# A change to a kernel

A Trainium2 kernel in Tile. Each change is traced through the code before it is run; then its result is given, and at the end why.

## The inputs

The reference program's inputs, by name, type and shape:

~~~text
L0_attn_x: float32 [4, 512, 128]
L0_attn_Wq: float32 [128, 128]
L0_attn_Wk: float32 [128, 128]
L0_attn_Wv: float32 [128, 128]
L0_attn_Wp: float32 [128, 128]
L0_attn_bp: float32 [128]
L0_attn_conv_w: float32 [128, 3]
L0_attn_conv_b: float32 [128]
L0_ffn_Wqkv: float32 [6, 128, 3072]
L0_ffn_q_scale: float32 [6, 64]
L0_ffn_k_scale: float32 [6, 64]
L0_ffn_Wo: float32 [6, 1024, 128]
L0_ffn_ln_g: float32 [6, 128]
L0_ffn_ln_b: float32 [6, 128]
L0_ffn_W1: float32 [6, 128, 682]
L0_ffn_b1: float32 [6, 682]
L0_ffn_W2: float32 [6, 341, 128]
L0_ffn_b2: float32 [6, 128]
L1_attn_Wq: float32 [128, 128]
L1_attn_Wk: float32 [128, 128]
L1_attn_Wv: float32 [128, 128]
L1_attn_Wo: float32 [128, 128]
L1_attn_alibi_slopes: float32 [16]
L1_attn_power: float32 [1]
L1_ffn_w_gate: int32 [384, 128]
L1_ffn_w_up: int32 [384, 128]
L1_ffn_w_down: int32 [128, 384]
~~~

## The kernel

This version passes the check below. Parts that the changes do not touch are left out, as marked.

~~~python
from contextlib import ExitStack
import concourse.bass as bass
import concourse.tile as tile
from concourse import mybir
from concourse.masks import make_identity
from concourse._compat import with_exitstack
F32 = mybir.dt.float32
I32 = mybir.dt.int32
BF16 = mybir.dt.bfloat16
AF = mybir.ActivationFunctionType
ALU = mybir.AluOpType
AX = mybir.AxisListType
PSUM = bass.MemoryType.PSUM
P = 128
NB, S, D = 4, 512, 128
DEPTH = 6
H0, DH0 = 16, 64
INNER = H0 * DH0
DIN = int(D * 4 * 2 / 3)
HCH = ((0, 128), (128, 128), (256, DIN - 256))
WIN = 32
KW = 2 * WIN
H1, DH1 = 16, 8
VA = DH1 + 1
HID = 384
@with_exitstack
def sandwich(ctx: ExitStack, tc: tile.TileContext, a: dict, out: bass.AP):
    nc = tc.nc
    const = ctx.enter_context(tc.tile_pool(name="const", bufs=1))
    stream = ctx.enter_context(tc.tile_pool(name="stream", bufs=1))
    ident = const.tile([P, P], F32, name="ident")
    make_identity(nc, ident)
    mean_w = const.tile([P, P], F32, name="mean_w")
    nc.vector.memset(mean_w, 1.0 / D)
    eps = const.tile([P, 1], F32, name="eps")
    nc.vector.memset(eps, 1e-5)
    def load(pool, name, src, dtype=F32, **kw):
        t = pool.tile(list(src.shape), dtype, name=name, **kw)
        nc.sync.dma_start(out=t, in_=src)
        return t
    cent = load(const, "cent", a["cent"])
    x = [stream.tile([P, S], F32, name=f"x{b}") for b in range(NB)]
    for b in range(NB):
        nc.sync.dma_start(out=x[b], in_=a["x"][:, b * S : (b + 1) * S])
    SETS = {
# ... lines 46 to 48 left out
    NOSYNC = mybir.DependencyInfo(mybir.DependencyClass.NoSync, mybir.DependencyReason.DATA)
    phase = {"set": None, "load": None, "used": [], "kept": False}
    def table_act(out, in_, func, **kw):
        if SETS[func] != phase["set"]:
            load_set = nc.scalar.preload_act_table_set(SETS[func])
            for name in () if phase["kept"] else phase["used"]:
                tc.add_manual_dep(load_set.ins, name, NOSYNC, reason="table phase")
            phase.update(set=SETS[func], load=load_set.ins.name, used=[])
        done = nc.scalar.activation(out, in_, func, **kw)
        if not phase["kept"]:
            tc.add_manual_dep(done.ins, phase["load"], NOSYNC, reason="table phase")
        phase["used"].append(done.ins.name)
    def layernorm(work, mm, src, tag="ln_xc"):
        pm = mm.tile([P, S], F32, tag="mm", name="ln_pm")
        nc.tensor.matmul(pm, lhsT=mean_w, rhs=src, start=True, stop=True)
        xc = work.tile([P, S], F32, tag=tag, name="ln_xc")
        nc.vector.tensor_tensor(xc, src, pm, ALU.subtract)
        sd = work.tile([P, S], F32, tag="ln_sd", name="ln_sd")
        nc.scalar.activation(sd, xc, AF.Square)
        pv = mm.tile([P, S], F32, tag="mm", name="ln_pv")
        nc.tensor.matmul(pv, lhsT=mean_w, rhs=sd, start=True, stop=True)
        table_act(sd, pv, AF.Ln, bias=eps)
        table_act(sd, sd, AF.Exp, scale=-0.5)
        return xc, sd
    def add_normed(work, mm, xb, y, tag="ln_xc"):
        xc, r = layernorm(work, mm, y, tag)
        nc.vector.tensor_tensor(xc, xc, r, ALU.mult)
        nc.gpsimd.tensor_tensor(xb, xb, xc, ALU.add)
    stack = ctx.enter_context(ExitStack())
    cp = stack.enter_context(tc.tile_pool(name="f0c", bufs=1))
    wp = stack.enter_context(tc.tile_pool(name="f0w", bufs=2))
    ws = {}
    def loaded(i, n, src, **kw):
        ws[i][n] = load(wp, f"{n}_{i}", src, tag=n, **kw)
    def load_qkv(i, hf, n):
        if n == 0:
            ws.setdefault(i, {})["qkv", hf] = wp.tile(
                [P, 3 * S], F32, tag=f"wqkv{hf}", name=f"wqkv{hf}_{i}"
            )
        at = slice(n * S, (n + 1) * S)
        nc.sync.dma_start(out=ws[i]["qkv", hf][:, at], in_=a["f0_wqkv"][i, hf][:, at])
    def rotary(i, n):
        tab = ws[i][f"tab{n}"]
        nc.gpsimd.tensor_tensor(
            tab, tab, ws[i]["qks"][:, n].unsqueeze(1).unsqueeze(1).to_broadcast([P, 4, 2, DH0]),
            ALU.mult,
        )
    halves = (
        (slice(0, 64), slice(WIN, WIN + S)), (slice(64, P), slice(WIN + 1, WIN + S + 1))
    )
    cur = slice(WIN, WIN + S)
    z = [cp.tile([P, WIN + S + 1], F32, name=f"z{b}") for b in range(NB)]
    with tc.tile_pool(name="a0w", bufs=1) as awp, tc.tile_pool(name="a0", bufs=4) as work, \
            tc.tile_pool(name="a0mm", bufs=8, space=PSUM) as mm:
        wq = load(awp, "wq", a["a0_wq"])
        wkv = load(awp, "wkv", a["a0_wkv"])
        par = load(awp, "par", a["a0_par"])
# ... lines 106 to 119 left out
        mask = cp.tile([P, 2, 4 * KW], BF16, name="mask")
        nc.gpsimd.tensor_copy(mask, mask_f)
        identb = cp.tile([P, P], BF16, name="identb")
        nc.gpsimd.tensor_copy(identb, ident)
        mean_c = cp.tile([P, 1], F32, name="mean_c")
        nc.gpsimd.memset(mean_c, 1.0 / D)
        mhalf = cp.tile([P, 4], F32, name="mhalf")
# ... lines 127 to 129 left out
        def bank():
            return mm.tile([P, S], F32, tag="mm", name="pm")
        def tile_of(n, tag=None):
            return work.tile([P, S], F32, tag=tag or n, name=n)
        def spread(pc):
            sd = tile_of("sd")
            nc.scalar.activation(sd, pc, AF.Square)
            yield
            pv = bank()
            nc.tensor.matmul(pv, lhsT=mean_w, rhs=sd, start=True, stop=True)
            table_act(sd, pv, AF.Ln, bias=eps)
            table_act(sd, sd, AF.Exp, scale=-0.5)
            yield
            return sd
        def linear(b):
# ... lines 145 to 163 left out
            qT, kt = tile_of("qT"), work.tile([P, 4, D], F32, name="kt")
            eq, ek = tile_of("eq"), work.tile([P, 4, D], F32, name="ek")
            nc.vector.tensor_scalar_min(eq, pq, 0.0)
            table_act(eq, eq, AF.Exp)
            vt = work.tile([P, 4, D + 1], F32, name="vt")
# ... lines 169 to 175 left out
            for h, pk in enumerate(pkv):
# ... lines 177 to 179 left out
                )
            nc.vector.scalar_tensor_tensor(qT, pq, 0.0, eq, ALU.max, ALU.add)
            loc = tile_of("loc")
            nc.scalar.activation(loc, xn, AF.Identity, bias=cb, scale=cw[:, 1:2])
            yield
            pst = bank()
# ... lines 186 to 190 left out
            kv = work.tile([P, D], F32, name="kv")
            nc.vector.tensor_tensor(kv, headmask, pst[:, 0:D], ALU.mult)
            ks = work.tile([P, D], F32, name="ks")
            nc.vector.tensor_scalar(ks, headmask, pst[:, D : D + 1], None, ALU.mult)
            yield
            pden = bank()
            nc.tensor.matmul(pden, lhsT=ks, rhs=qT, start=True, stop=True)
            pnum = bank()
            nc.tensor.matmul(pnum, lhsT=kv, rhs=qT, start=True, stop=True)
            den = tile_of("den", "eq")
            nc.vector.tensor_scalar_max(den, pden, 1e-6)
            table_act(den, den, AF.Ln)
            table_act(den, den, AF.Exp, scale=-1.0)
            nc.vector.scalar_tensor_tensor(
                loc[:, 1:S], xn[:, 0 : S - 1], cw[:, 0:1], loc[:, 1:S], ALU.mult, ALU.add
            )
            nc.vector.scalar_tensor_tensor(
                loc[:, 0 : S - 1], xn[:, 1:S], cw[:, 2:3], loc[:, 0 : S - 1], ALU.mult, ALU.add
            )
            yield
            nc.vector.tensor_tensor(den, den, pnum, ALU.mult)
            nc.gpsimd.tensor_tensor(loc, loc, den, ALU.add)
            yield
            po = bank()
            nc.tensor.matmul(po, lhsT=wo, rhs=loc, start=True, stop=True)
            y = tile_of("y", "qT")
            nc.scalar.activation(y, po, AF.Identity, bias=bp)
            yield
            pc = bank()
            nc.tensor.matmul(pc, lhsT=cent, rhs=y, start=True, stop=True)
            r = yield from spread(pc)
            nc.vector.tensor_tensor(y, pc, r, ALU.mult)
            nc.vector.tensor_tensor(x[b], x[b], y, ALU.add)
            yield
            pc = bank()
            nc.tensor.matmul(pc, lhsT=cent, rhs=x[b], start=True, stop=True)
            r = yield from spread(pc)
            for rows, cols in halves:
                nc.vector.tensor_tensor(z[b][rows, cols], pc[rows, :], r[rows, :], ALU.mult)
        phase["kept"] = True
        with tc.manual_schedule():
            going = [linear(b) for b in range(NB)]
            while going:
                going = [g for g in going if next(g, going) is not going]
        phase["kept"] = False
    with tc.tile_pool(name="f0", bufs=2) as work, \
            tc.tile_pool(name="f0mm", bufs=3, space=PSUM) as mm, \
            tc.tile_pool(name="f0sc", bufs=1, space=PSUM) as scp, \
            tc.tile_pool(name="f0py", bufs=1, space=PSUM) as pyp, \
            tc.tile_pool(name="f0av", bufs=1, space=PSUM) as avp:
        def bias_late(i):
            w = ws[i]
            pb = mm.tile([P, S], F32, tag="mm", name="pb")
            for k in range(6):
                h0, m = HCH[k % 3]
                nc.tensor.matmul(
                    pb[:m, k : k + 1],
                    lhsT=w["w1"][:, (k // 3) * DIN + h0 : (k // 3) * DIN + h0 + m],
                    rhs=w["par"][:, 5:6], start=True, stop=True,
                )
            w["bias"] = bias = wp.tile([P, 6], F32, tag="bias", bufs=1, name=f"bias_{i}")
            for c, m in ((0, P), (1, P), (2, HCH[2][1])):
                nc.vector.tensor_tensor(
                    bias[:m, c::3], pb[:m, c:6:3], w["par"][:m, 7 + c : 13 : 3], ALU.add
                )
        steps = [(i, b, hf) for i in range(DEPTH) for b in range(NB) for hf in range(2)]
        LAST = 4 * len(steps)
        proj = {}
        def project(k, j):
            i, b, hf = steps[k]
            n, t = divmod(j, 4)
            if j == 0:
                proj[k] = {
                    "ss": work.tile([P, 2, 4, 8], F32, name="ss"), "r": {}, "sq": {}, "t12": {}
                }
            pp = mm.tile([P, S], F32, tag="mm", name="pp")
            nc.tensor.matmul(
                pp, lhsT=z[b][:, WIN + t * P : WIN + (t + 1) * P],
                rhs=ws[i]["qkv", hf][:, n * S : (n + 1) * S], start=True, stop=True,
            )
            proj[k]["pp"] = pp
        def rotate(k, j):
            i = steps[k][0]
            o, (n, t) = proj[k], divmod(j, 4)
            t12 = o["t12"][j] = work.tile([P, 2, 8, DH0], F32, name="t12")
            nc.vector.tensor_tensor(
                t12,
                o["pp"].rearrange("p (h d) -> p h d", d=DH0).unsqueeze(1)
                .to_broadcast([P, 2, 8, DH0]),
                ws[i][f"tab{n}"][:, t].unsqueeze(2).to_broadcast([P, 2, 8, DH0]),
                ALU.mult,
            )
            sq = o["sq"][j] = work.tile([P, S], F32, tag="ln_sd", name="sq")
            nc.scalar.activation(sq, o["pp"], AF.Square)
        def rotated(k, j):
            o, (n, t) = proj[k], divmod(j, 4)
            r = o["r"][j] = work.tile(
                [P, 8, 2, 32], F32, tag=("rq", "rk")[n], bufs=(5, 6)[n], name="r"
            )
            t12 = o["t12"].pop(j)
            t1 = t12[:, 0].rearrange("p h (s d) -> p h s d", d=32)
            t2 = t12[:, 1].rearrange("p h (s d) -> p h s d", d=32)
            nc.gpsimd.tensor_tensor(r, t1, t2[:, :, ::-1, :], ALU.add)
        def squared(k, j):
            o, (n, t) = proj[k], divmod(j, 4)
            nc.vector.tensor_reduce(
                o["ss"][:, n, t, :], o["sq"].pop(j).rearrange("p (h d) -> p h d", d=DH0), AX.X,
                ALU.add,
            )
        def norms(k):
            o = proj[k]
            rn = o["rn"] = work.tile([P, 2, 4, 8], F32, bufs=3, name="rn")
            nc.vector.tensor_scalar_max(o["ss"], o["ss"], 1e-24)
            table_act(rn, o["ss"], AF.Ln)
            table_act(rn, rn, AF.Exp, scale=-0.5)
        def refined(k):
            o, flat = proj[k], "p n t h -> p (n t h)"
            y, ss = o["rn"].rearrange(flat), o["ss"].rearrange(flat)
            tn = work.tile([P, 2 * 4 * 8], F32, name="tn")
            nc.vector.scalar_tensor_tensor(tn, y, -0.5, y, ALU.mult, ALU.mult)
            nc.vector.tensor_tensor(tn, tn, ss, ALU.mult)
            nc.vector.scalar_tensor_tensor(y, tn, 1.5, y, ALU.add, ALU.mult)
        def normed(k, t):
            o = proj[k]
            v = o["r"][4 + t].rearrange("p h s d -> p h (s d)")
            nc.gpsimd.tensor_tensor(
                v, v, o["rn"][:, 1, t].unsqueeze(2).to_broadcast([P, 8, DH0]), ALU.mult
            )
        def turn_k(k, t):
            o = proj[k]
            if t == 0:
                o["kT"] = work.tile([P, 4, WIN + S], F32, name="kT")
                nc.gpsimd.memset(o["kT"][:, :, 0:WIN], 0.0)
            flat = o["r"].pop(4 + t).rearrange("p h s d -> p (h s d)")
            tp = mm.tile([P, 4, P], F32, tag="mm", name="tp")
            for p in range(4):
                nc.tensor.transpose(tp[:, p, :], flat[:, p * P : (p + 1) * P], ident)
            nc.scalar.copy(o["kT"][:, :, WIN + t * P : WIN + (t + 1) * P], tp)
        def flip_q(k, t):
            o = proj[k]
            if t == 0:
                o["qb"] = work.tile([P, 4, 4, 4, 32], F32, name="qb")
            nc.vector.transpose(
                o["qb"][:, :, :, t, :].rearrange("p f a q -> p a f q"),
                o["r"].pop(t).rearrange("p h s d -> p (h s) d").rearrange(
                    "p (a f) d -> p a f d", f=4
                ),
            )
        def place_q(k, n):
            o = proj[k]
            if n == 0:
                o["qT"] = work.tile([P, 4, 4, 4, 32], F32, name="qT")
            for f in range(4):
                nc.sync.dma_start(
                    out=o["qT"][32 * f : 32 * f + 32, n], in_=o["qb"][32 * n : 32 * n + 32, f]
                )
        def value(k, t):
            i, b, hf = steps[k]
            o = proj[k]
            if t == 0:
                o["vn"] = work.tile([P, 4, S], F32, name="vn")
            pv = mm.tile([P, S], F32, tag="mm", name="pv")
            nc.tensor.matmul(
                pv, lhsT=z[b][:, WIN + t * P : WIN + (t + 1) * P],
                rhs=ws[i]["qkv", hf][:, 2 * S :], start=True, stop=True,
            )
            nc.scalar.copy(o["vn"][:, t, :], pv)
            if t == 3:
                vn = o["vn"]
                ve = work.tile([P, 4, S], F32, name="ve")
                nc.sync.dma_start(out=ve[32:P], in_=vn[0:96])
                nc.sync.dma_start(out=ve[0:32, 1:4], in_=vn[96:P, 0:3])
                nc.sync.dma_start(out=ve[0:32, 0], in_=vn[96:P, 3])
                o["vs"] = (ve, vn)
        def score(k, p):
            o = proj[k]
            sc = scp.tile([P, 2, S], F32, tag="sc", name="sc")
            scores = o["sc"] = sc[:, :, 0 : 4 * KW].rearrange("p e (j k) -> p e j k", k=KW)
            for w in range(4):
                for e in range(2):
                    rows = slice(64 * e, 64 * e + 64)
                    nc.tensor.matmul(
                        sc[32 * w : 32 * w + 32, e, 0 : 4 * KW],
                        lhsT=identb[rows, 64 * e : 64 * e + 32], rhs=mask[rows, int(w == 0)],
                        start=True, stop=False, skip_group_check=True,
                    )
            for j in range(4):
                for w in range(4):
                    q0 = j * P + w * WIN
                    for e in range(2):
                        rows = slice(64 * e, 64 * e + 64)
                        nc.tensor.matmul(
                            scores[32 * w : 32 * w + 32, e, j, :],
                            lhsT=o["qT"][rows, w, p, j, :],
                            rhs=o["kT"][rows, p, q0 : q0 + KW],
                            start=False, stop=True, skip_group_check=True,
                        )
            top = o["top"] = work.tile([P, 2, 4], F32, name="top")
            nc.vector.tensor_reduce(top, scores, AX.X, ALU.max, negate=True)
            o["rq"] = o["rn"][:, 0, :, 2 * p : 2 * p + 2]
            nc.vector.tensor_tensor(top, top, o["rq"].rearrange("p j e -> p e j"), ALU.mult)
            o["pr"] = work.tile([P, 2, 4, KW], F32, name="pr")
            o["den"] = work.tile([P, 2, 4], F32, name="den")
        def exponentials(k, e):
            o = proj[k]
            for j in range(4):
                table_act(
                    o["pr"][:, e, j, :], o["sc"][:, e, j, :], AF.Exp,
                    bias=o["top"][:, e, j : j + 1], scale=o["rq"][:, j, e : e + 1],
                    accum_out=o["den"][:, e, j : j + 1],
                )
        def normalise(k):
            o = proj[k]
            nc.vector.reciprocal(o["den"], o["den"])
            nc.gpsimd.tensor_tensor(
                o["pr"], o["pr"], o["den"].unsqueeze(3).to_broadcast([P, 2, 4, KW]), ALU.mult
            )
            return o["pr"]
        def by_key(pr):
            blocks = work.tile([P, 2, 8, 32], F32, name="blocks")
            nc.vector.transpose(
                blocks.rearrange("p b n q -> p n b q"),
                pr.rearrange("p e j (b q) -> p (e j) b q", q=32),
            )
            pT = work.tile([P, 2, 8, 32], F32, name="pT")
            for h in (0, 64):
                even, odd = slice(h, h + 32), slice(h + 32, h + 64)
                nc.sync.dma_start(out=pT[odd, 0], in_=blocks[even, 1])
                nc.sync.dma_start(out=pT[even, 1], in_=blocks[odd, 0])
            return pT, blocks
        def in_place(pT, blocks):
            for h in (0, 64):
                even, odd = slice(h, h + 32), slice(h + 32, h + 64)
                nc.gpsimd.tensor_copy(pT[even, 0], blocks[even, 0])
                nc.gpsimd.tensor_copy(pT[odd, 1], blocks[odd, 1])
        def weighted(k, p, pT):
            vs = proj[k]["vs"]
            av = avp.tile([P, 2, S], F32, name="av")
            for j in range(4):
                for c in range(2):
                    for h in range(2):
                        rows = slice(64 * h, 64 * h + 64)
                        for e in range(2):
                            nc.tensor.matmul(
                                av[64 * e : 64 * e + 64, h, 64 * j + 32 * c : 64 * j + 32 * c + 32],
                                lhsT=vs[c][rows, j, (2 * p + e) * DH0 : (2 * p + e + 1) * DH0],
                                rhs=pT[rows, c, 4 * e + j, :], start=True, stop=True,
                            )
            return av[:, :, 0:256].rearrange("p h (j c) -> p j h c", j=4)
        def output(i, c, t, py):
            nc.tensor.matmul(py, lhsT=ws[i]["wo"][:, c, :], rhs=t, start=(c == 0), stop=(c == 7))
        ff = {}
        def ff_part(i, b, part):
            w, zb = ws[i], z[b]
            if part == 1:
                for rows, cols in halves:
                    nc.vector.tensor_tensor(
                        zb[rows, cols], zb[rows, cols], ff["py"][rows, :], ALU.add
                    )
            elif part == 2:
                pc = mm.tile([P, S], F32, tag="mm", name="pc")
                nc.tensor.matmul(pc, lhsT=cent, rhs=zb[:, cur], start=True, stop=True)
                ff["sq"] = work.tile([P, S], F32, tag="ffsq", bufs=1, name="ffsq")
                nc.scalar.activation(ff["sq"], pc, AF.Square)
                ff["xg"] = work.tile([P, S], F32, tag="xg", bufs=1, name="xg")
                nc.scalar.activation(ff["xg"], pc, AF.Copy, scale=w["par"][:, 4:5])
            elif part == 3:
                pv = mm.tile([P, S], F32, tag="mm", name="pvar")
                for t in range(4):
                    nc.tensor.matmul(
                        pv[:, t : t + 1], lhsT=ff["sq"][:, t * P : (t + 1) * P], rhs=mean_c,
                        start=True, stop=True,
                    )
                rs = ff["rs"] = work.tile([P, 4], F32, name="rs")
                nc.vector.tensor_scalar_add(rs, pv[:, 0:4], 1e-5)
                nc.gpsimd.tensor_tensor(rs, rs, mhalf, ALU.pow)
            elif part == 4:
                pr = mm.tile([P, S], F32, tag="mm", name="prs")
                for t in range(4):
                    nc.tensor.matmul(
                        pr[:, t * P : (t + 1) * P],
                        lhsT=ff["rs"][:, t : t + 1].to_broadcast([P, P]),
                        rhs=ident, start=True, stop=True,
                    )
                nc.vector.tensor_tensor(ff["xg"], ff["xg"], pr, ALU.mult)
            elif part == 5:
                ff["gl"] = []
                for c, (h0, m) in enumerate(HCH):
                    pg = mm.tile([P, S], F32, tag="mm", name="pg")
                    nc.tensor.matmul(
                        pg[:m], lhsT=w["w1"][:, DIN + h0 : DIN + h0 + m], rhs=ff["xg"],
                        start=True, stop=True,
                    )
                    gl = work.tile([P, S], F32, tag="gl", bufs=3, name="gl")
                    table_act(gl[:m], pg[:m], AF.Gelu, bias=w["bias"][:m, 3 + c : 4 + c])
                    ff["gl"].append(gl)
            else:
                for c in ((0, 1), (2,))[part - 6]:
                    h0, m = HCH[c]
                    pa = mm.tile([P, S], F32, tag="mm", name="pa")
                    nc.tensor.matmul(
                        pa[:m], lhsT=w["w1"][:, h0 : h0 + m], rhs=ff["xg"], start=True, stop=True
                    )
                    gl = ff["gl"][c]
                    nc.vector.scalar_tensor_tensor(
                        gl[:m], pa[:m], w["bias"][:m, c : c + 1], gl[:m], ALU.add, ALU.mult
                    )
                if part == 7:
                    py = mm.tile([P, S], F32, tag="mm", name="py")
                    for c, (_, m) in enumerate(HCH):
                        nc.tensor.matmul(
                            py, lhsT=w["w2"][:m, c, :], rhs=ff["gl"][c][:m, :],
                            start=(c == 0), stop=(c == 2),
                        )
                    for rows, cols in halves:
                        nc.vector.scalar_tensor_tensor(
                            zb[rows, cols], py[rows, :], w["par"][rows, 6:7], zb[rows, cols],
                            ALU.add, ALU.add,
                        )
        res = {}
        def residual(b, part):
            if not res:
                t = wp.tile([P, 3 * S], F32, tag="wqkv0", name="res")
                res.update(y=t[:, 0:S], sd=t[:, S : 2 * S])
            y, sd = res["y"], res["sd"]
            if part == 1:
                for rows, cols in halves:
                    nc.gpsimd.tensor_copy(y[rows, :], z[b][rows, cols])
            elif part == 2:
                pc = mm.tile([P, S], F32, tag="mm", name="pc")
                nc.tensor.matmul(pc, lhsT=cent, rhs=y, start=True, stop=True)
                nc.scalar.activation(sd, pc, AF.Square)
                nc.vector.tensor_copy(y, pc)
            elif part == 3:
                pv = mm.tile([P, S], F32, tag="mm", name="pv")
                nc.tensor.matmul(pv, lhsT=mean_w, rhs=sd, start=True, stop=True)
                table_act(sd, pv, AF.Ln, bias=eps)
                table_act(sd, sd, AF.Exp, scale=-0.5)
            elif part == 4:
                nc.vector.tensor_tensor(y, y, sd, ALU.mult)
                nc.gpsimd.tensor_tensor(x[b], x[b], y, ALU.add)
        def inside(s, ahead):
            k, q = divmod(s + ahead, 4)
            return (k, q) if 0 <= k < len(steps) else None
        bias_late(0)
        def weights(i, at):
            if i > 0 and at == 9:
                loaded(i, "par", a["f0_par"][i], bufs=1)
                loaded(i, "w1", a["f0_w1"][i], bufs=1)
            elif i > 0 and at == 10:
                loaded(i, "w2", a["f0_w2"][i], bufs=1)
            elif i > 0 and at == 12:
                bias_late(i)
            if i + 1 == DEPTH:
                return
            i += 1
            if at in (5, 6, 7):
                load_qkv(i, 0, at - 5)
            elif at in (11, 13, 14):
                load_qkv(i, 1, (11, 13, 14).index(at))
            elif at == 15:
                loaded(i, "wo", a["f0_wo"][i])
            elif at == 17:
                loaded(i, "qks", a["f0_qks"][i], bufs=1)
                loaded(i, "tab0", a["rot"][:, 0])
            elif at == 18:
                loaded(i, "tab1", a["rot"][:, 1])
            elif at in (19, 20):
                rotary(i, at - 19)
        phase["kept"] = True
        with tc.manual_schedule():
            for s in range(-9, LAST + 14):
                here, late, rot, flip = inside(s, 0), inside(s, -1), inside(s, 9), inside(s, 8)
                fold, turn, val = inside(s, 5), inside(s, 4), inside(s, 3)
                if rot:
                    project(rot[0], 2 * rot[1])
                if late:
                    exponentials(late[0], 1)
                if rot:
                    rotate(rot[0], 2 * rot[1])
                if turn:
                    turn_k(*turn)
                    place_q(*turn)
                back = inside(s, -3)
                if back:
                    i, b, hf = steps[back[0]]
                    c = 4 * hf + back[1]
                    if c == 0:
                        ff["py"] = pyp.tile([P, S], F32, name="py")
                    output(i, c, attn, ff["py"])
                if fold and fold[1] == 0:
                    norms(fold[0])
                if rot:
                    rotated(rot[0], 2 * rot[1])
                if flip:
                    flip_q(*flip)
                if late:
                    pr = normalise(late[0])
                if rot:
                    project(rot[0], 2 * rot[1] + 1)
                    rotate(rot[0], 2 * rot[1] + 1)
                    rotated(rot[0], 2 * rot[1] + 1)
                if here:
                    score(*here)
                back = inside(s, -2)
                if back:
                    av = weighted(*back, by_keys)
                    attn = work.tile([P, S], F32, tag="attn", name="attn")
                    nc.scalar.copy(attn.rearrange("p (j h c) -> p j h c", j=4, h=2), av)
                if late:
                    by_keys, blocks = by_key(pr)
                if fold and fold[1] == 0:
                    refined(fold[0])
                if rot:
                    squared(rot[0], 2 * rot[1])
                    squared(rot[0], 2 * rot[1] + 1)
                if fold:
                    normed(*fold)
                if late:
                    in_place(by_keys, blocks)
                if here:
                    exponentials(here[0], 0)
                if val:
                    value(*val)
                done, part = divmod(s - 1, 8)
                if 1 <= part and 1 <= done <= DEPTH * NB:
                    ff_part(*divmod(done - 1, NB), part)
                if 1 <= part and DEPTH * NB - NB + 2 <= done <= DEPTH * NB + 1:
                    residual(done - 2 - NB * (DEPTH - 1), part)
                if here:
                    weights(*divmod(s, 32))
        phase["kept"] = False
    stack.close()
    with tc.tile_pool(name="a1w", bufs=1) as wp, tc.tile_pool(name="a1", bufs=2) as work, \
            tc.tile_pool(name="a1s", bufs=3, space=PSUM) as sp, \
            tc.tile_pool(name="a1o", bufs=2, space=PSUM) as op:
# ... lines 627 to 629 left out
        far = load(wp, "far", a["far"])
        par = load(wp, "par", a["a1_par"])
        selden = load(wp, "selden", a["selden"])
        tri = load(wp, "tri", a["tri"])
        power = par[:, 8:9]
        scale = 1.0 / DH1**0.5 * 16.0
        two = wp.tile([P, 1], F32, name="two")
        nc.vector.memset(two, 2.0)
        one = wp.tile([P, 1], F32, name="one")
        nc.vector.memset(one, 1.0)
        tiny = wp.tile([P, 1], F32, name="tiny")
        nc.vector.memset(tiny, 1e-6)
        mp = wp.tile([P, 1], F32, name="mp")
        nc.vector.memset(mp, 10000.0)
        table_act(mp, mp, AF.Ln, bias=two, scale=2.0)
        nc.vector.tensor_scalar(mp, mp, -1.0, None, ALU.mult)
        table_act(mp, mp, AF.Exp, scale=power)
        masked = wp.tile([P, S], F32, name="masked")
        nc.vector.tensor_scalar(masked, tri, mp, None, ALU.mult)
        ext = []
        for n in range(2):
            e = wp.tile([P, 4, S], F32, name=f"ext{n}")
            for g in range(4):
                nc.vector.tensor_scalar(
                    e[:, g], far[:, n], par[:, 4 * n + g : 4 * n + g + 1], None, ALU.mult
                )
            ext.append(e)
        def normed(src, dst):
            pm = sp.tile([P, 2, S], F32, tag="sc", name="ln")
            nc.tensor.matmul(pm[:, 0], lhsT=mean_w, rhs=src, start=True, stop=True)
            nc.vector.tensor_tensor(dst, src, pm[:, 0], ALU.subtract)
            sd = work.tile([P, S], F32, tag="ln_sd", name="ln_sd")
            nc.scalar.activation(sd, dst, AF.Square)
            nc.tensor.matmul(pm[:, 1], lhsT=mean_w, rhs=sd, start=True, stop=True)
            table_act(sd, pm[:, 1], AF.Ln, bias=eps)
            table_act(sd, sd, AF.Exp, scale=-0.5)
            nc.gpsimd.tensor_tensor(dst, dst, sd, ALU.mult)
        RUNS = (((0, 0, 0),), ((3, 3, 0), (1, 1, P)), ((2, 2, 0),))
        WIDTH = (S, S, 2 * P)
        def projected(b):
            xn = work.tile([P, S], F32, name="xn")
            normed(x[b], xn)
            qk = []
            for n in range(2):
                t = work.tile([P, 4, S], F32, tag=f"qk{n}", name="qk")
                for g2 in range(2):
                    pq = sp.tile([P, 2, S], F32, tag="sc", name="pq")
                    for e in range(2):
                        nc.tensor.matmul(
                            pq[:, e], lhsT=wqk[:, n, 2 * g2 + e, :], rhs=xn, start=True, stop=True
                        )
                    at = slice(2 * g2, 2 * g2 + 2)
                    if n == 0:
                        nc.vector.scalar_tensor_tensor(
                            t[:, at], pq, scale, ext[n][:, at], ALU.mult, ALU.add
                        )
                    else:
                        nc.vector.tensor_tensor(t[:, at], pq, ext[n][:, at], ALU.add)
                qk.append(t)
            va = work.tile([P, 4, H1, 32], F32, name="va")
            nc.gpsimd.memset(va, 0.0)
            nc.gpsimd.memset(va[:, :, :, DH1 : DH1 + 1], 1.0)
            pv = sp.tile([P, 2, S], F32, tag="sc", name="pv")
            for k in range(4):
                nc.tensor.matmul(
                    pv[:, 0, k * P : (k + 1) * P], lhsT=xn[:, k * P : (k + 1) * P], rhs=wv,
                    start=True, stop=True,
                )
            for k in range(4):
                nc.scalar.copy(
                    va[:, k, :, 0:DH1],
                    pv[:, 0, k * P : (k + 1) * P].rearrange("p (h d) -> p h d", d=DH1),
                )
            return qk, va
        def scores(qk, g, i):
            la = work.tile([P, 4, S], F32, tag="la", bufs=3, name="la")
            lb = work.tile([P, 4, S], F32, tag="lb", bufs=5, name="lb")
            pss = [sp.tile([P, 2, S], F32, tag="sc", name="ps") for _ in range(2)]
            for k, q0, at in RUNS[i]:
                n = (4 - k) * P
                for h in range(4):
                    nc.tensor.matmul(
                        pss[h // 2][:, h % 2, at : at + n],
                        lhsT=qk[1][32 * h : 32 * h + 32, g, k * P : (k + 1) * P],
                        rhs=qk[0][32 * h : 32 * h + 32, g, q0 * P : q0 * P + n],
# ... lines 715 to 717 left out
            for u in range(2):
                src, up = pss[u][:, :, 0:n], lb[:, 2 * u : 2 * u + 2, 0:n]
                nc.vector.tensor_scalar(up, src, 0.0, None, ALU.max)
                nc.vector.scalar_tensor_tensor(
                    la[:, 2 * u : 2 * u + 2, 0:n], up, 2.0, src, ALU.mult, ALU.subtract
                )
            return la[:, :, 0:n], lb[:, :, 0:n]
        def logs(la, lb):
            table_act(la, la, AF.Ln, bias=two, scale=2.0)
            table_act(lb, lb, AF.Ln, bias=one, scale=2.0)
            nc.gpsimd.tensor_tensor(lb, lb, la, ALU.subtract)
        def powers(lb, i):
            table_act(lb, lb, AF.Exp, scale=power)
            for _, _, at in RUNS[i]:
                d = lb[:, :, at : at + P]
                nc.gpsimd.affine_select(
                    out=d, in_=d, pattern=[[0, 4], [1, P]], compare_op=ALU.is_ge,
                    fill=0.0, base=0, channel_multiplier=-1,
                )
        def masked_sums(va, g):
            po = op.tile([P, S], F32, tag="po", name="po")
            for k in (3, 2, 1, 0):
                nc.tensor.matmul(
                    po[:, 0 : (k + 1) * P],
                    lhsT=va[:, k, 4 * g : 4 * g + 4, :].rearrange("p h d -> p (h d)"),
                    rhs=masked[:, (3 - k) * P :],
                    start=(k == 3), stop=False, skip_group_check=True,
                )
            return po
        def values(va, g, i, po, lb):
            for k, _, at in RUNS[i]:
                n = (4 - k) * P
                for h in range(4):
                    nc.tensor.matmul(
                        po[32 * h : 32 * h + 32, k * P : S],
                        lhsT=va[:, k, 4 * g + h, :], rhs=lb[:, h, at : at + n],
                        start=False, stop=(k == 2), skip_group_check=True,
                    )
        def normalised(po):
            os = work.tile([P, S], F32, name="os")
            nc.scalar.copy(os, po)
            pd = sp.tile([P, 2, S], F32, tag="sc", name="pd")
            nc.tensor.matmul(pd[:, 0], lhsT=selden, rhs=os, start=True, stop=True)
            rd = work.tile([P, S], F32, name="rd")
            table_act(rd, pd[:, 0], AF.Ln, bias=tiny)
            table_act(rd, rd, AF.Exp, scale=-1.0)
            on = work.tile([P, S], F32, tag="on", bufs=5, name="on")
            nc.gpsimd.tensor_tensor(on, os, rd, ALU.mult)
            return on
        def finish(b, ons):
            py = op.tile([P, S], F32, tag="po", name="py")
            for g in range(4):
                nc.tensor.matmul(
                    py, lhsT=wo[:, g, :], rhs=ons[g], start=(g == 0), stop=(g == 3)
                )
            y = work.tile([P, S], F32, name="y")
            nc.scalar.copy(y, py)
            yn = work.tile([P, S], F32, name="yn")
            normed(y, yn)
            nc.gpsimd.tensor_tensor(x[b], x[b], yn, ALU.add)
        parts = [(b, g, i) for b in range(NB) for g in range(4) for i in range(3)]
        proj = {0: projected(0)}
# ... lines 780 to 801 left out
    with tc.tile_pool(name="f1w", bufs=1) as wp, tc.tile_pool(name="f1", bufs=2) as work, \
            tc.tile_pool(name="f1mm", bufs=6, space=PSUM) as mm:
        ws = []
        for n in ("wg", "wu", "wd"):
            raw = load(wp, f"{n}_int", a[f"f1_{n}"], I32)
            t = wp.tile([P, HID], F32, name=n)
# ... lines 808 to 811 left out
        for b in range(NB):
            xc, r = layernorm(work, mm, x[b])
            xn = work.tile([P, S], F32, bufs=4, name="xn")
# ... lines 815 to 817 left out
        for xn in xns:
            hs = []
            for c in range(3):
                pg = mm.tile([P, S], F32, tag="mm", name="pg")
                nc.tensor.matmul(pg, lhsT=wg[:, c * P : (c + 1) * P], rhs=xn, start=True, stop=True)
                pu = mm.tile([P, S], F32, tag="mm", name="pu")
                nc.tensor.matmul(pu, lhsT=wu[:, c * P : (c + 1) * P], rhs=xn, start=True, stop=True)
                hh = work.tile([P, S], F32, tag="hh", bufs=6, name="hh")
# ... lines 826 to 828 left out
            py = mm.tile([P, S], F32, tag="mm", name="py")
# ... lines 830 to 833 left out
            y = work.tile([P, S], F32, bufs=4, name="y")
# ... lines 835 to 839 left out
def constants():
# ... lines 841 to 847 left out
    scale = base[None, :] ** ((t - f(S // 2)) / f(WIN // 2))[:, None]
    inv = f(1.0) / scale
    cos, sin = np.cos(freqs), np.sin(freqs)
    rot = np.stack(
        [
            np.stack([np.concatenate([cos, cos], 1) * np.tile(m, 2),
                      np.concatenate([sin, -sin], 1) * np.tile(m, 2)], 1)
# ... lines 855 to 858 left out
    rot = rot.reshape(4, P, 2, 2, DH0).transpose(1, 2, 0, 3, 4)
# ... lines 860 to 897 left out
    par = np.zeros((DEPTH, P, 13), f)
    par[:, :, 4], par[:, :, 5], par[:, :, 6] = i["L0_ffn_ln_g"], i["L0_ffn_ln_b"], i["L0_ffn_b2"]
    w2 = np.zeros((DEPTH, P, 3, D), f)
# ... lines 901 to 914 left out
    par = np.ones((4, 32, 9), f)
# ... lines 916 to 924 left out
def kernel(**inputs):
# ... lines 926 to 932 left out
    for name, v in host.items():
        v = np.ascontiguousarray(v)
        arrays[f"in_{name}"] = v
        args[name] = nc.dram_tensor(
            f"in_{name}", v.shape, mybir.dt.from_np(v.dtype), kind="ExternalInput"
        ).ap()
    out = nc.dram_tensor("out_0", (D, NB * S), F32, kind="ExternalOutput").ap()
# ... lines 940 to 945 left out
~~~

## The check

Each version is built for the chip and then run in the instruction-level simulator with its race detector on. The run must end, and the outputs must be finite and agree with the reference within bounds. A version can fail by a data race, a semaphore race, a deadlock, NaN or inf, wrong values, a read of memory that it has not written, or a refusal by the build. The simulator fills memory that was never written with NaN and refuses most reads of bytes that still belong to an earlier tile. Tile gives a tile its slot at its first write; tiles of one tag take their slots in the order in which the code first writes them, while other ready work may be reordered; a deadlock over slots is found when the kernel is built. The race detector takes semaphore waits and drains, with what follows from them, as order. Queue order serves between TensorE's matmuls and transposes, except in the row-tile case below; on another engine it does not order a compute instruction's write after an earlier compute instruction's read, whatever the distance. It also counts as data races, when nothing orders them, two engines on one PSUM bank and 32-partition quadrant, reads included; two matmuls from different row tiles of one tiling mode into one bank and quadrant; and two Pool instructions in which different Q7 cores both read or both write the same 16 partitions, the cores being counted from each operand's start partition. A wait on an engine's compute instruction covers its earlier compute instructions. Most reads of SBUF or PSUM bytes last written under another tensor's name are refused, padding included.

## Change 1, to the kernel above

~~~diff
--- before.py
+++ after.py
@@ -325,7 +325,7 @@
             tp = mm.tile([P, 4, P], F32, tag="mm", name="tp")
             for p in range(4):
                 nc.tensor.transpose(tp[:, p, :], flat[:, p * P : (p + 1) * P], ident)
-            nc.scalar.copy(o["kT"][:, :, WIN + t * P : WIN + (t + 1) * P], tp)
+            return o["kT"][:, :, WIN + t * P : WIN + (t + 1) * P], tp
         def flip_q(k, t):
             o = proj[k]
             if t == 0:
@@ -344,7 +344,7 @@
                 nc.sync.dma_start(
                     out=o["qT"][32 * f : 32 * f + 32, n], in_=o["qb"][32 * n : 32 * n + 32, f]
                 )
-        def value(k, t):
+        def value(k, t, copy):
             i, b, hf = steps[k]
             o = proj[k]
             if t == 0:
@@ -354,7 +354,7 @@
                 pv, lhsT=z[b][:, WIN + t * P : WIN + (t + 1) * P],
                 rhs=ws[i]["qkv", hf][:, 2 * S :], start=True, stop=True,
             )
-            nc.scalar.copy(o["vn"][:, t, :], pv)
+            copy(o["vn"][:, t, :], pv)
             if t == 3:
                 vn = o["vn"]
                 ve = work.tile([P, 4, S], F32, name="ve")
@@ -386,9 +386,10 @@
                             start=False, stop=True, skip_group_check=True,
                         )
             top = o["top"] = work.tile([P, 2, 4], F32, name="top")
-            nc.vector.tensor_reduce(top, scores, AX.X, ALU.max, negate=True)
+            raw = sc[:, 0, 4 * KW : 4 * KW + 8].rearrange("p (e j) -> p e j", e=2)
+            nc.vector.tensor_reduce(raw, scores, AX.X, ALU.max, negate=True)
             o["rq"] = o["rn"][:, 0, :, 2 * p : 2 * p + 2]
-            nc.vector.tensor_tensor(top, top, o["rq"].rearrange("p j e -> p e j"), ALU.mult)
+            nc.vector.tensor_tensor(top, raw, o["rq"].rearrange("p j e -> p e j"), ALU.mult)
             o["pr"] = work.tile([P, 2, 4, KW], F32, name="pr")
             o["den"] = work.tile([P, 2, 4], F32, name="den")
         def exponentials(k, e):
@@ -399,9 +400,11 @@
                     bias=o["top"][:, e, j : j + 1], scale=o["rq"][:, j, e : e + 1],
                     accum_out=o["den"][:, e, j : j + 1],
                 )
+        def inverse(k):
+            o = proj[k]
+            nc.vector.reciprocal(o["den"], o["den"])
         def normalise(k):
             o = proj[k]
-            nc.vector.reciprocal(o["den"], o["den"])
             nc.gpsimd.tensor_tensor(
                 o["pr"], o["pr"], o["den"].unsqueeze(3).to_broadcast([P, 2, 4, KW]), ALU.mult
             )
@@ -484,7 +487,7 @@
                     gl = work.tile([P, S], F32, tag="gl", bufs=3, name="gl")
                     table_act(gl[:m], pg[:m], AF.Gelu, bias=w["bias"][:m, 3 + c : 4 + c])
                     ff["gl"].append(gl)
-            else:
+            elif part < 8:
                 for c in ((0, 1), (2,))[part - 6]:
                     h0, m = HCH[c]
                     pa = mm.tile([P, S], F32, tag="mm", name="pa")
@@ -495,18 +498,18 @@
                     nc.vector.scalar_tensor_tensor(
                         gl[:m], pa[:m], w["bias"][:m, c : c + 1], gl[:m], ALU.add, ALU.mult
                     )
-                if part == 7:
-                    py = mm.tile([P, S], F32, tag="mm", name="py")
-                    for c, (_, m) in enumerate(HCH):
-                        nc.tensor.matmul(
-                            py, lhsT=w["w2"][:m, c, :], rhs=ff["gl"][c][:m, :],
-                            start=(c == 0), stop=(c == 2),
-                        )
-                    for rows, cols in halves:
-                        nc.vector.scalar_tensor_tensor(
-                            zb[rows, cols], py[rows, :], w["par"][rows, 6:7], zb[rows, cols],
-                            ALU.add, ALU.add,
-                        )
+            else:
+                py = mm.tile([P, S], F32, tag="mm", name="py")
+                for c, (_, m) in enumerate(HCH):
+                    nc.tensor.matmul(
+                        py, lhsT=w["w2"][:m, c, :], rhs=ff["gl"][c][:m, :],
+                        start=(c == 0), stop=(c == 2),
+                    )
+                for rows, cols in halves:
+                    nc.vector.scalar_tensor_tensor(
+                        zb[rows, cols], py[rows, :], w["par"][rows, 6:7], zb[rows, cols],
+                        ALU.add, ALU.add,
+                    )
         res = {}
         def residual(b, part):
             if not res:
@@ -534,10 +537,9 @@
             return (k, q) if 0 <= k < len(steps) else None
         bias_late(0)
         def weights(i, at):
-            if i > 0 and at == 9:
+            if i > 0 and at == 10:
                 loaded(i, "par", a["f0_par"][i], bufs=1)
                 loaded(i, "w1", a["f0_w1"][i], bufs=1)
-            elif i > 0 and at == 10:
                 loaded(i, "w2", a["f0_w2"][i], bufs=1)
             elif i > 0 and at == 12:
                 bias_late(i)
@@ -559,17 +561,26 @@
                 rotary(i, at - 19)
         phase["kept"] = True
         with tc.manual_schedule():
-            for s in range(-9, LAST + 14):
-                here, late, rot, flip = inside(s, 0), inside(s, -1), inside(s, 9), inside(s, 8)
-                fold, turn, val = inside(s, 5), inside(s, 4), inside(s, 3)
+            for s in range(-10, LAST + 14):
+                here, late = inside(s, 0), inside(s, -1)
+                rot, rotl, flip = inside(s, 10), inside(s, 9), inside(s, 9)
+                fold, turn, val = inside(s, 6), inside(s, 5), inside(s, 3)
+                done, part = divmod(s - 1, 8)
+                copy = nc.scalar.copy
+                if part == 5 and 1 <= done <= DEPTH * NB:
+                    copy = nc.vector.tensor_copy
+                if fold and fold[1] > 0:
+                    normed(*fold)
+                if here:
+                    score(*here)
                 if rot:
                     project(rot[0], 2 * rot[1])
-                if late:
-                    exponentials(late[0], 1)
+                if here:
+                    exponentials(here[0], 0)
                 if rot:
                     rotate(rot[0], 2 * rot[1])
                 if turn:
-                    turn_k(*turn)
+                    place, tp = turn_k(*turn)
                     place_q(*turn)
                 back = inside(s, -3)
                 if back:
@@ -578,41 +589,46 @@
                     if c == 0:
                         ff["py"] = pyp.tile([P, S], F32, name="py")
                     output(i, c, attn, ff["py"])
+                if late:
+                    inverse(late[0])
+                if rotl:
+                    squared(rotl[0], 2 * rotl[1] + 1)
                 if fold and fold[1] == 0:
                     norms(fold[0])
                 if rot:
                     rotated(rot[0], 2 * rot[1])
-                if flip:
-                    flip_q(*flip)
                 if late:
                     pr = normalise(late[0])
                 if rot:
                     project(rot[0], 2 * rot[1] + 1)
+                if here:
+                    exponentials(here[0], 1)
+                if turn:
+                    nc.scalar.copy(place, tp)
+                if rot:
                     rotate(rot[0], 2 * rot[1] + 1)
-                    rotated(rot[0], 2 * rot[1] + 1)
-                if here:
-                    score(*here)
+                if fold and fold[1] == 0:
+                    refined(fold[0])
                 back = inside(s, -2)
                 if back:
                     av = weighted(*back, by_keys)
                     attn = work.tile([P, S], F32, tag="attn", name="attn")
-                    nc.scalar.copy(attn.rearrange("p (j h c) -> p j h c", j=4, h=2), av)
+                    copy(attn.rearrange("p (j h c) -> p j h c", j=4, h=2), av)
                 if late:
                     by_keys, blocks = by_key(pr)
+                if rot:
+                    rotated(rot[0], 2 * rot[1] + 1)
+                    squared(rot[0], 2 * rot[1])
                 if fold and fold[1] == 0:
-                    refined(fold[0])
-                if rot:
-                    squared(rot[0], 2 * rot[1])
-                    squared(rot[0], 2 * rot[1] + 1)
-                if fold:
                     normed(*fold)
                 if late:
                     in_place(by_keys, blocks)
-                if here:
-                    exponentials(here[0], 0)
+                if flip:
+                    flip_q(*flip)
                 if val:
-                    value(*val)
-                done, part = divmod(s - 1, 8)
+                    value(*val, copy)
+                if part == 0 and 2 <= done <= DEPTH * NB + 1:
+                    ff_part(*divmod(done - 2, NB), 8)
                 if 1 <= part and 1 <= done <= DEPTH * NB:
                     ff_part(*divmod(done - 1, NB), part)
                 if 1 <= part and DEPTH * NB - NB + 2 <= done <= DEPTH * NB + 1:
~~~

### Trace

1. The hunks in order.
 - `turn_k` returns the `kT` slice and `tp` (tag `mm`, 3 banks) and no longer copies.
 - `value` takes `copy`.
 - `score` puts the row maxima in `raw`, which is columns 256 to 263 of bank e=0 of `sc`, then multiplies into `top`.
 - `inverse(k)` takes the reciprocal of `o["den"]` out of `normalise`.
 - ff part 7 loses the `w2` matmuls and the `zb` update; these become part 8.
 - `par` and `w1` load at 10 instead of 9.
 - The loop starts at -10. `rot` is `inside(s, 10)`, `rotl` and `flip` are `inside(s, 9)`, `fold` is 6 and `turn` is 5.
 - `score(*here)` moves to the top, and both `exponentials` calls now take `here`. `inverse`, `squared`, `refined`, `flip_q` and the copies move, and part 8 is called when `part == 0`.

2. `tp` lifetime in the three `mm` slots. Order in a trip: `project(2q)`, `rotate` (its readers), the `tp` transposes, `project(2q+1)`, then `nc.scalar.copy(place, tp)`. When the second `pp` is first written, `tp` still waits for its copy, and the first `pp` has both readers already issued. At most `tp` and the new `pp` hang on later code. A third slot exists, so no wait cycle forms. The later `pv`, `pc` and `pg` come after the copy.

3. `raw` legality. `sc` is [P, 2, 512] F32, and `scores` covers columns 0 to 255 of each bank. Columns 256 to 263 are unused by the matmuls. VectorE writes 4-byte words there, which the Trainium skill's PSUM page allows, and the following `tensor_tensor` has one PSUM input, `raw`, with `rq` in SBUF. `raw` is written by the reduce before it is read, under the same tile. Nothing accumulates onto it.

4. Pipeline of rotated tiles, for step k.
 - `rot` puts j=0,1 at s=4k-10, j=2,3 at 4k-9, j=4,5 at 4k-8 and j=6,7 at 4k-7.
 - `flip_q` t=0..3 runs at 4k-9..4k-6, at the end of the trip. `rq` peaks at 4 live, with 5 buffers.
 - `turn_k` runs at 4k-5..4k-2. `rk` holds 4 after 4k-7 and peaks at 5 at 4k-3, with 6 buffers.
 - `squared` for j=7 comes through `rotl` at 4k-6, ahead of `norms` at 4k-6. All of `ss` is therefore written.
 - `refined` and `normed` t=0 follow in that trip. `normed` t=1 at 4k-5 precedes `turn_k` t=1 at 4k-4.

5. `ln_sd` has two slots. At the end of a trip the odd `sq` remains. The next trip's `rotate(2q)` takes the second slot, `squared(rotl...)` frees the odd one, and the second `rotate` takes it. That fits.

6. `qT` and `kT` have 2 buffers. Step k+2 first writes them at s=4(k+2)-5=4k+3. The last reader of step k is `score(k, 3)` at s=4k+3, now at the top of the trip and so ahead of `turn_k` and `place_q`. `rn` has 3 buffers, is made at 4k-6, 4k-2 and 4k+2, and the first is last read at 4k+3, before 4k+6. `qb` is written 4k-9..4k-6 and read 4k-5..4k-2; two suffice. `vn` of step k+2 begins at 4k+5, after `weighted(k, 3)` in that trip. No slot deadlock appears.

7. ff timing. For group d, part 1 is at s=8d+2, after the eighth `output` at the same s. Part 7 is at 8d+8 and part 8 at 8d+9. The last group of layer i has d=4i+4, so part 8 falls at 32(i+1)+9, one trip before the `par`/`w1`/`w2` reload at 10. The new layer's part 2 reads `par` at 32(i+1)+11. The next layer's `project` reads `z[b]` from 8d+14, after 8d+9. For d=24, part 8 is at 201, inside the range that ends at 205. Residual part 1 follows at 8(d+1)+2. `gl` has three slots, written at 8d+6, last read at 8d+9 and rewritten at 8d+14. All hold.

8. Which tiles do `inverse(late[0])` and `normalise(late[0])` touch? `score` ends with `o["pr"] = work.tile(...)` and `o["den"] = work.tile(...)`, stored per k, not per (k, p). `inverse` reads `o = proj[k]` and `nc.vector.reciprocal(o["den"], o["den"])`. Before the change, `exponentials(late[0], 1)` and `normalise(late[0])` ran ahead of `score(*here)`, so `late` still found its own tiles.

9. Trips by hand.
 - s=0: `here`=(0,0), `late`=None. `score(0, 0)` stores `pr_0` and `den_0`. Both `exponentials` fill them.
 - s=1: `here`=(0,1), `late`=(0,0). `score(0, 1)` replaces `proj[0]["den"]` with `den_1` and `["pr"]` with `pr_1`. `exponentials(0, 0)` writes `pr_1[:, 0]` and `den_1[:, 0, :]`.
 - Then `inverse(0)` takes the reciprocal of all of `den_1`, [P, 2, 4]. Its half `[:, 1, :]` is written only by `exponentials(here[0], 1)`, which stands later in the same trip.
 - `normalise(0)` likewise multiplies all of `pr_1`, whose half e=1 has no writer yet.

10. Could anything supply those bytes? `den` has the pool default of 2 buffers. `den_0` and `den_1` take different slots or, at best, the same bytes under another tile's name. The second slot has never carried this tag at s=1, so the bytes are unwritten or left by an earlier pool. Tile orders conflicting accesses as the code states them, so the reciprocal comes before the e=1 accumulations. The manual schedule does not swap a read after a later writer.

11. A middle trip, s=4: `here`=(1,0), `late`=(0,3). The dictionaries differ, so `late` finds `proj[0]`, whose `den_3` has been completed, and this trip is sound. At s=5 the mistake recurs. Three of four trips are wrong. Had the read been permitted, `pr_0` would never be normalised and the values would be wrong anyway.

12. The remaining moves. `by_keys` from trip s-1 is consumed by `weighted` before `by_key` rebinds it. `attn` is read by `output` before its rebinding. `copy` on VectorE reads PSUM `av` or `pv` and writes SBUF, which is legal. Lines 106 to 119 and 127 to 129 are left out; the finding does not rest on them.

13. Weighing. Steps 2 to 7 give no cycle at build time and no illegal operand. The fault of step 9 is certain on every schedule: at s=1 the VectorE reciprocal reads `den[:, 1, :]` before any write to that tile's half. The expected first failure is that read being refused. NaN spreading from never-written bytes is the next possibility, and wrong values would lie behind both.

Verdict before the run: it reads memory that it has not written, or goes out of bounds (chance of passing: 3 in 100).

### Result

The version read memory that it had not written, or went out of bounds.

~~~text
RuntimeError: Attempt to read data for sbuf tensor den_925 (id: 181) accessed memory that's partially uninitialized
~~~

## Trying a fix

Step 9 already found this fault. `den_925` is the tile `score(0, 1)` put into `proj[0]["den"]`: in trip s=1 `inverse(late[0])` reads its second half before `exponentials(here[0], 1)` writes it, hence "partially uninitialized". Both `inverse` and `normalise` need the tiles that `late` held before `score(*here)`.

~~~diff
--- before.py
+++ after.py
@@ -401,13 +401,10 @@
                     accum_out=o["den"][:, e, j : j + 1],
                 )
-        def inverse(k):
-            o = proj[k]
-            nc.vector.reciprocal(o["den"], o["den"])
-        def normalise(k):
-            o = proj[k]
+        def inverse(den):
+            nc.vector.reciprocal(den, den)
+        def normalise(pr, den):
             nc.gpsimd.tensor_tensor(
-                o["pr"], o["pr"], o["den"].unsqueeze(3).to_broadcast([P, 2, 4, KW]), ALU.mult
-            )
-            return o["pr"]
+                pr, pr, den.unsqueeze(3).to_broadcast([P, 2, 4, KW]), ALU.mult
+            )
         def by_key(pr):
             blocks = work.tile([P, 2, 8, 32], F32, name="blocks")
@@ -570,4 +567,6 @@
                 if part == 5 and 1 <= done <= DEPTH * NB:
                     copy = nc.vector.tensor_copy
+                if late:
+                    pr, den = proj[late[0]]["pr"], proj[late[0]]["den"]
                 if fold and fold[1] > 0:
                     normed(*fold)
@@ -591,5 +590,5 @@
                     output(i, c, attn, ff["py"])
                 if late:
-                    inverse(late[0])
+                    inverse(den)
                 if rotl:
                     squared(rotl[0], 2 * rotl[1] + 1)
@@ -599,5 +598,5 @@
                     rotated(rot[0], 2 * rot[1])
                 if late:
-                    pr = normalise(late[0])
+                    normalise(pr, den)
                 if rot:
                     project(rot[0], 2 * rot[1] + 1)
~~~

`pr` and `den` are taken before `score(*here)` rebinds them, so each trip finishes the tiles that both `exponentials` calls filled one trip earlier, also where k changes. Two buffers suffice: the tile made at s+1 is used while that of s is finished, and s+2 takes the freed slot. The other pipelines recount within their buffers. The remaining risk is a fault beyond trip s=1 that the refused read hid, such as a race around the new `raw` columns; a pass is likely. Chance of passing: 84 in 100.

The patched version passed the check.

The pass confirms that `inverse` and `normalise` need the previous pair's tiles. It proves neither the moves nor the `raw` columns one by one, and the patched version was not run on a chip. The patch cures the fault: the arithmetic now acts on completed tiles, with no added ordering instruction. It gives up no part of the change.

## Why change 1 failed

The rule that decides is that most reads, the reciprocal's here included, need an earlier write of all their bytes under the same tile's name; it comes from the stated check. Before the change, `exponentials(late[0], 1)` and `normalise(late[0])` preceded `score(*here)`, which protected the handles stored per `k`.

A chip would be harmed too (not run). By the code, at s=1 the previous pair's `pr_0` is never normalised and `by_key` receives the new `pr_1`.

The trace in hindsight. The verdict before the run was right. Step 8 decided it, by seeing that `den` and `pr` are "stored per k, not per (k, p)"; step 9 gave the event order.

Step 11 is false: for s=4 it says "this trip is sound" and then "Three of four trips are wrong". At s=3 `inverse(0)` had already inverted the e=0 half of `den_3`, and `normalise(0)` had scaled that half of `pr_3`. At s=4 both act again, so the e=0 scaling is undone. All four trips of the cycle are wrong.

The result settles the doubt of step 10: nothing supplied the missing bytes. The patched version keeps `raw`, so its pass supports step 3.

To carry over. When a pipelined loop moves the producer of the current item ahead of the consumer of the previous one, check the key under which each shared handle is stored and whether both items have the same key.
